# A change to a kernel

A Trainium2 kernel in raw Bass. Each change is traced through the code before it is run; then its result is given, and at the end why.

## The inputs

The reference program's inputs, by name, type and shape:

~~~text
L0_attn_x: float32 [8, 512, 128]
L0_attn_ln_gamma: float32 [128]
L0_attn_ln_beta: float32 [128]
L0_attn_W_in: float32 [128, 512]
L0_attn_conv_w: float32 [256, 1, 4]
L0_attn_conv_b: float32 [256]
L0_attn_A_log: float32 [16]
L0_attn_B_mat: float32 [16, 256]
L0_attn_C_mat: float32 [256, 16]
L0_attn_D_vec: float32 [256]
L0_attn_Wd: float32 [256, 256]
L0_attn_bd: float32 [256]
L0_attn_W_out: float32 [256, 128]
L0_ffn_router_w: float32 [128, 8]
L0_ffn_router_b: float32 [8]
L0_ffn_expert_w: float32 [8, 128, 128]
L0_ffn_expert_b: float32 [8, 128]
L1_attn_w_Q: float32 [128, 128]
L1_attn_w_K: float32 [128, 128]
L1_attn_w_V: float32 [128, 128]
L1_ffn_ew: float32 [6, 3]
L1_ffn_act_w: float32 [6]
L1_ffn_We: float32 [20, 128, 128]
L1_ffn_be: float32 [20, 128]
L1_ffn_Wq: float32 [6, 128, 128]
L1_ffn_Wk: float32 [6, 128, 128]
L1_ffn_Wv: float32 [6, 128, 128]
L1_ffn_Wo: float32 [6, 128, 128]
L1_ffn_ln_g: float32 [128]
L1_ffn_ln_b: float32 [128]
~~~

## The kernel

This version passes the check below. Parts that the changes do not touch are left out, as marked.

~~~python
from contextlib import ExitStack
# ... lines 2 to 8 stand in the diff
P = 128
NB = 8
L = 512
D = 128
NT = L // P
DI = 256
NH = DI // P
NS = 16
KC = 4
NE = 8
NODES = 6
HU = 8
GH = 4
LEAD = 36
COL = 32
# ... lines 24 to 32 stand in the diff
WN = WA + 2 * P + 1
def need(e, sem, value):
    if isinstance(value, int) and value <= 0:
        return
    e.wait_ge(sem, value)
def build(nc, a):
    f = lambda name, shape: nc.dram_tensor(name, shape, F32).ap()
    w_d = f("w_d", (NODES, P, WN))
    dB_d = f("dB_d", (NB, NS, 2, L))
    hs_d = f("hs_d", (NB, NS, L))
    x2T_d, x2_d, x3_d = f("x2T_d", (NB, P, L)), f("x2_d", (NB, P, NT * D)), f("x3_d", (NB, P, NT * D))
    nodes_d = f("nodes_d", (NODES * NB, P, L))
    with ExitStack() as ctx:
        def sb(name, shape, dt=F32):
            return ctx.enter_context(nc.sbuf_tensor(name, shape, dt))
        def sem(name):
            return ctx.enter_context(nc.semaphore(name))
        bank_x = ctx.enter_context(nc.psum_tensor("bank_x", [P, 2, 1024], F32))
# ... lines 51 to 58 stand in the diff
        cvh = sb("cvh", [P, NH, KC + 1])
        gb = sb("gb", [P, 2])
        alog = sb("alog", [P, 1])
        aneg = sb("aneg", [P, 2])
        w_in = sb("w_in", [P, 2 * DI])
        wd = sb("wd", [P, NH, DI])
        w_out = sb("w_out", [P, NH, D])
        woh = sb("woh", [P, NH, D])
        bmt = sb("bmt", [P, NH, NS])
        cmt = sb("cmt", [NS, DI])
        mean_w = sb("mean_w", [P, NS])
        rw = sb("rw", [P, NE])
        rb = sb("rb", [P, NE])
        rank = sb("rank", [P, NE])
        xw = sb("xw", [P, NE * D])
# ... lines 74 to 85 stand in the diff
        o = [0]
        def cut(n):
            o[0] += n
            return at[:, o[0] - n:o[0]]
        st_qk = [cut(WA + 2 * L) for _ in range(2)]
        st_v = [cut(P + L) for _ in range(2)]
# ... lines 92 to 99 stand in the diff
        o2 = [0]
        def cut2(n):
            o2[0] += n
            return atb[:, o2[0] - n:o2[0]]
        vaug = [at[:, o_ * 1024:(o_ + 1) * 1024].rearrange("p (c h m) -> p c h m", c=NT, h=HU) for o_ in (10, 11)]
        assert NT * HU * COL == 1024 and max(o[0], NODES * (PKC + WN + 1)) <= 10 * 1024
        ctx_sb = cut2(L)
        ctxT = cut2(L)
        no_sb = cut2(L)
# ... lines 109 to 117 stand in the diff
        rs = cut2(NT)
        rs0 = cut2(NT)
        mv2 = cut2(NT * 2).rearrange("p (t s) -> p t s", t=NT)
        rs2, rs20 = cut2(NT), cut2(NT)
        stt2 = cut2(NT * 6).rearrange("p (t s) -> p t s", t=NT)
        nT, zn = cut2(L), cut2(L)
        assert o2[0] <= 6144, o2
        w0 = [0]
# ... lines 126 to 160 left out
        bx0, bx1 = bank_x[:, 0, :], bank_x[:, 1, :]
        sec = lambda t, h: t[:, h * 512:(h + 1) * 512]
        s_w = sem("weights_in")
        s_id = sem("identity_ready")
# ... lines 165 to 168 left out
        S = {}
# ... lines 170 to 172 left out
        def before(e, name, b, n=1):
# ... lines 174 to 179 left out
        passed = sem("wait_passed")
# ... lines 181 to 187 left out
        names("f_", "x3_in", "tT_ps", "tT_ev", "mv", "rs", "rs_link", "nm", "z", "mv2", "rs2", "rs2_link", "y", "out", "link", "link2", "plink")
# ... lines 189 to 191 left out
              "x2in", "x3", "x3out", "mv", "rs", "ones")
        class Kind:
            pass
        UC, U = 2 * NB, 2 * NB + NODES * NB
        QC, QU = UC // RING, U // RING
        U_LAST = (NODES - 1) * NB
        kc, kn = Kind(), Kind()
        kc.node, kc.hd, kc.terms, kc.loads_qk, kc.loads_v = False, 8, TERMS_8, 1, 1
# ... lines 200 to 206 stand in the diff
            x = Kind()
            x.q, x.r = q + r // RING, r % RING
            x.u = RING * x.q + x.r
            if isinstance(q, int):
                if not 0 <= x.u < U:
                    return None
                c = kc if x.u < UC else kn
            x.c, x.un = c, x.u - UC
            x.b = 2 * x.q + x.r // 2
            x.half = x.r % 2
            x.turn = x.q - QC * c.node
            return x
        def only(x, node):
            return x if x is not None and x.c.node == node else None
        def units(e, body):
            for r in range(RING):
                body(kc, 0, r)
            with e.Fori(1, QC - 1) as it:
                for r in range(RING):
                    body(kc, it, r)
            for q in (QC - 1, QC):
                for r in range(RING):
                    body(None, q, r)
            with e.Fori(QC + 1, QU - 2) as it:
                for r in range(RING):
                    body(kn, it, r)
            for q in (QU - 2, QU - 1):
                for r in range(RING):
                    body(kn, q, r)
        def final(x):
            if x is None or not isinstance(x.un, int) or x.un < U_LAST:
# ... lines 238 to 245 stand in the diff
        def led(c, q, r, k, i):
# ... lines 247 to 252 stand in the diff
            return (at_(c, q, r), 1) if k == 0 else (at_(c, q, r + 1), 0)
        def read_group(c, q, r, k):
            return at_(c, q, r + 1), k
        def staged(e, body, depth):
            for b in range(depth - 1):
                body(b)
            with e.Fori(depth - 1, NB) as it:
                body(it)
# ... lines 261 to 265 left out
        def _(sp):
# ... lines 267 to 271 left out
            def weights(group, done):
                for dst, src in group:
                    sp.dma_start(dst, src).then_inc(done, 16)
            def row(t, i):
                return t[bass.ds(i, 1)].rearrange("o p n -> (o p) n")
            def when(*waits):
                for x, v in waits:
                    need(sp, x, v)
                    if not isinstance(v, int):
                        sp.sem_inc(passed, 1)
            def tokens(t, i):
                return t[bass.ds(i, 1)].rearrange("o (t p) d -> p (o t) d", p=P)
            def body(b):
# ... lines 285 to 293 left out
                if batch(b):
                    when((S["a_mb_ev"], b + 2))
                    for t, first in ((0, COL), (1, 0)):
                        sp.dma_start(dB_d[bass.ds(b, 1)][:, :, t, :].rearrange("o n l -> (o n) l"),
                                     dbx[first:first + NS, :]).then_inc(S["a_dB_out"], 16)
# ... lines 299 to 304 left out
            def load_qk(x):
                if x is None:
                    return
                t, done = st_qk[x.half], S[f"c_qk{x.half}"]
                when((S["c_kh_ps"], x.u - 1), *[(S["c_qh_ps"], x.un - 1)] * x.c.node)
                if x.c.node:
                    when((S["c_store"], 16 * (x.un + 1)))
                    sp.dma_start(t[:, 0:WA], row(w_d, x.un // NB)[:, 0:WA]).then_inc(done, 16)
                    sp.dma_start(t[:, WA:WA + L], row(nodes_d, x.un)).then_inc(done, 16)
                    sp.dma_start(t[:, WA + L:WA + 2 * L], row(nodes_d, (x.un // 40) * NB + x.un % NB)).then_inc(done, 16)
                else:
                    sp.dma_start(t[:, WA:WA + L], row(x2T_d, x.u // 2)).then_inc(done, 16)
            def load_v(x):
                if x is None:
                    return
                t, done = st_v[x.half], S[f"c_v{x.half}"]
                when((S["c_v_ev"], x.u - 1))
                if x.c.node:
                    when((S["c_store"], 16 * (x.un + 1)))
                    sp.dma_start(t[:, 0:P], row(w_d, x.un // NB)[:, WA:WA + P]).then_inc(done, 16)
                    sp.dma_start(t[:, P:P + L], row(nodes_d, ((x.un // NB + 1) // 2) * NB + x.un % NB)).then_inc(done, 16)
                else:
                    sp.dma_start(t[:, P:P + L], row(x2T_d, x.u // 2)).then_inc(done, 16)
            def load_o(x):
                x = only(x, True)
                if x is None:
                    return
                when((S["c_wo_ev"], x.un - 1))
                sp.dma_start(st_o[x.half], row(w_d, x.un // NB)[:, WA + P:WN]).then_inc(S[f"c_o{x.half}"], 16)
            def stack(x):
                if x is None:
                    return
                n = x.c.np_
# ... lines 338 to 348 stand in the diff
                    return
                when((S["c_store"], 16 * (NB + x.un)), (S["c_wo_ev"], x.un + 1))
                sp.dma_start(row(nodes_d, x.un + NB), no_sb).then_inc(S["c_store"], 16)
            def store_x3(x):
                x = only(x, False)
                if x is None or not x.half:
                    return
                when((S["c_store"], 16 * x.b), (S["c_x3T_ev"], x.b + 1))
# ... lines 357 to 376 left out
            def body(b):
# ... lines 378 to 387 left out
                if isinstance(b, int) and b == NB + 1:
                    sp.wait_ge(S["b_outT"], 16 * (NB - 2) + 1)
                    sp.wait_ge(S["p_out"], 16)
                    load_qk(at_(kc, 0, 0))
                    load_qk(at_(kc, 0, 1))
                    load_v(at_(kc, 0, 0))
                if isinstance(b, int) and b == NB + 2:
                    sp.wait_ge(S["c_ones"], RING)
                    stack(at_(kc, 0, 0))
# ... lines 397 to 404 left out
            load_v(at_(kc, 0, 1))
            load_qk(at_(kc, 0, 2))
            stack(at_(kc, 0, 1))
            load_qk(at_(kc, 0, 3))
            stack(at_(kc, 0, 2))
# ... lines 410 to 420 left out
            load_x3(at_(kn, QU - 1, RING - 1))
            for r in (RING - 2, RING - 1):
                store_out(at_(kn, QU - 1, r))
            sp.wait_ge(S["c_store"], 16 * NODES * NB)
            sp.wait_ge(S["c_x3out"], 16 * NB)
            sp.wait_ge(S["f_out"], 16 * NB)
        @block.gpsimd
        def _(pool):
# ... lines 429 to 435 stand in the diff
            pool.memset(mean_w[:, :], 1.0 / DI).then_inc(s_c, 1)
            pool.memset(cbuf[:, :, 0:KC], 0.0).then_inc(s_c, 1)
            for e_ in range(NE):
# ... lines 439 to 448 stand in the diff
                pool.tensor_tensor(t0, mv_[:, :, 1], eps, ALU.add).then_inc(link[0], 1)
                pool.wait_ge(*link)
                pool.tensor_tensor(t1, t0, half[:, :], ALU.pow).then_inc(done, 1)
            with pool.Fori(0, NB) as b:
                rstd(mva, rsa0, rsa, eps_ln[:, :], (S["a_mv"], b + 2), (S["a_rs_link"], b + 2), S["a_rs"])
# ... lines 454 to 469 stand in the diff
                need(pool, S["c_kf_ev"], x.u + 1)
                pool.sem_inc(passed, 1)
                in_parts(kf, kp_, base, S["c_sp"], 1 if x.c.node else 2)
# ... lines 473 to 479 stand in the diff
                    return
                rstd(mv, rs0, rs, eps_ln[:, :], (S["c_mv"], x.b + 1), (S["c_plink"], x.b + 1), S["c_rs"])
            def body(b):
                b2 = b - 2
                if batch(b2):
                    rstd(mvb, rsb0, rsb, eps_ln[:, :], (S["b_mv2"], b2 + 2), (S["b_rs2_link"], b2 + 2), S["b_rs2"])
                if batch(b):
                    rstd(mva, rsa0, rsa, eps_ln[:, :], (S["b_mv"], b + 2), (S["b_rs_link"], b + 2), S["b_rs"])
                if isinstance(b, int) and b == NB:
# ... lines 489 to 495 stand in the diff
            split(at_(kc, 0, 1))
            split(at_(kc, 0, 2))
            g3, b3 = (lngb[:, j, :].unsqueeze(1).broadcast_to([P, NT, D]) for j in range(2))
            z3, x33 = (t.rearrange("p (t d) -> p t d", t=NT) for t in (zn, x2s))
            def final_sum(x):
                j = final(x)
                if j is None:
                    return
# ... lines 504 to 521 left out
            end = at_(kn, QU - 1, RING - 1)
# ... lines 523 to 525 left out
        def _(act):
# ... lines 527 to 530 left out
            act.activation(aneg[:, 1:2], aneg[:, 0:1], ACT.Copy, scale=-1.0).then_inc(S["r_A"], 1)
            def body(b):
                b0, b1, b2 = b, b - 1, b - 2
                if batch(b0):
                    now(act, "a_hT_ps", b0)
                    before(act, "a_win_ps", b0)
                    act.activation(hT, bank_m[:, :], ACT.Identity, bias=gb[:, 1:2], scale=gb[:, 0:1]).then_inc(S["a_hT_ev"], 1)
# ... lines 538 to 549 left out
                if batch(b0):
                    now(act, "a_win_ps", b0)
                    before(act, "a_yh", b0)
                    act.activation(cbuf[:, :, KC:KC + L], bx0.rearrange("p (h n) -> p h n", h=NH), ACT.Copy).then_inc(S["a_xs_ev"], 1)
                    before(act, "a_xs", b0)
                    act.activation(tg, bx1.rearrange("p (h n) -> p h n", h=NH), ACT.Tanh, scale=0.5).then_inc(S["a_tg"], 1)
                if batch(b2):
                    now(act, "a_mb_ps", b2)
                    before(act, "a_dB_out", b2, 32)
                    act.activation(dbx[0:NS, :], bank_o[0:NS, :], ACT.Copy)
                    act.activation(dbx[COL:COL + NS, :], bank_o[COL:COL + NS, :], ACT.Copy).then_inc(S["a_mb_ev"], 1)
# ... lines 561 to 564 left out
            def ev_qT(x):
# ... lines 566 to 568 left out
                need(act, S["c_qT_ps"], x.un + 1)
                need(act, S["c_wo_ev"], x.un - RING + 1)
                act.activation(q_sb[x.r], bank_m[:, :], ACT.Identity, bias=st_qk[x.half][:, 3 * P:3 * P + 1]).then_inc(S["c_q_ev"], 1)
            def ev_kh(x):
# ... lines 573 to 575 left out
                if x.c.node:
                    need(act, S["c_sp"], 2 * x.u - 1)
                    act.activation(kf, bank_m[:, :], ACT.Identity, bias=st_qk[x.half][:, 3 * P + 1:WA]).then_inc(S["c_kf_ev"], 1)
                else:
                    need(act, S["c_sp"], 2 * x.u)
                    act.activation(kf, bank_m[:, :], ACT.Copy).then_inc(S["c_kf_ev"], 1)
            def ev_qh(x):
# ... lines 583 to 585 left out
                need(act, S["c_qh_ps"], x.un + 1)
                need(act, S["c_sp"], 2 * x.u)
                act.activation(qf, bank_m[:, :], ACT.Copy).then_inc(S["c_qf_ev"], 1)
            def ev_v(x):
                if x is None:
                    return
                need(act, S["c_v_ps"], x.u + 1)
                need(act, S["c_pv_ps"], 4 * (x.u - 2) + 4)
                act.activation(vaug[x.half][:, :, :, 0:x.c.hd],
                               bank_m[:, 0:NT * x.c.np_].rearrange("p (k h m) -> p k h m", k=NT, h=HU), ACT.Copy).then_inc(S["c_v_ev"], 1)
            def ev_m(x, k):
                if x is None:
# ... lines 598 to 607 stand in the diff
                G = 2 * x.u + k
                need(act, S["c_pv_ps"], 2 * G + 2)
                need(act, S["c_ot_ps"], G)
                act.activation(ot_sb, bank_o[:, :], ACT.Copy).then_inc(S["c_pv_ev"], 1)
            def ev_cT(x):
                x = only(x, True)
                if x is None:
                    return
                need(act, S["c_cT_ps"], x.un + 1)
                need(act, S["c_wo_ps"], x.un)
                act.activation(ctxT, bank_m[:, :], ACT.Copy).then_inc(S["c_cT_ev"], 1)
            def ev_x3T(x):
# ... lines 620 to 624 left out
                act.activation(no_sb, bank_m[:, :], ACT.Copy).then_inc(S["c_x3T_ev"], 1)
            def ev_final(x):
# ... lines 627 to 631 left out
                act.activation(nT, bank_m[:, :], ACT.Copy).then_inc(S["f_tT_ev"], 1)
            def exp(x, k, i):
                G = 2 * x.u + k
                kp, h = i // GH, i % GH
                need(act, S["c_st_ps"], 8 * G + i + 1)
                if h == 0:
                    need(act, S["c_pv_ps"], 2 * (G - 1) + kp + 1)
                act.activation(PT[:, kp, h, :, :], bank_x[:, i % 2, :].rearrange("p (c n) -> p c n", c=2),
                               ACT.Exp, scale=x.c.scale).then_inc(S["c_ex"], 1)
            def scale(b, t):
                now(act, "b_e_ps", b, NT, t + 1)
                need(act, S["b_red"], NT * b + t)
                for e_ in range(NE):
                    i = act.activation(scaled[t % 2][:, e_, :], bank_x[:, t % 2, e_ * D:(e_ + 1) * D], ACT.Identity, scale=lgm[:, t, e_:e_ + 1])
                i.then_inc(S["b_sc"], 1)
            def body(b):
                b1, b2 = b - 1, b - 2
                if batch(b1):
                    now(act, "b_xT_ps", b1)
                    before(act, "b_e_ps", b1, NT)
                    act.activation(hT, bank_m[:, :], ACT.Copy).then_inc(S["b_xT_ev"], 1)
                if batch(b2):
                    scale(b2, NT - 1)
                if batch(b1):
# ... lines 656 to 664 left out
                    act.activation(mgT, bank_m[0:NE, :], ACT.Copy).then_inc(S["b_mgT_ev"], 1)
                    scale(b1, 1)
                if batch(b2):
                    now(act, "b_x2T_ps", b2)
                    before(act, "b_outT", b2, 16)
                    act.activation(x2Tw, bank_m[:, :], ACT.Copy).then_inc(S["b_x2T_ev"], 1)
                if batch(b1):
                    scale(b1, 2)
                if isinstance(b, int) and b == NB:
                    ev_kh(at_(kc, 0, 0))
            staged(act, body, 3)
            ev_v(at_(kc, 0, 0))
            ev_kh(at_(kc, 0, 1))
            ev_m(at_(kc, 0, 0), 0)
            ev_kh(at_(kc, 0, 2))
# ... lines 680 to 700 left out
                                ev_kh(only(ahead, True))
                            if i == 7:
                                ev_qh(ahead)
                                ev_x3T(last)
            units(act, body)
            end = at_(kn, QU - 1, RING - 1)
            ev_pv(end, 1)
            ev_cT(end)
# ... lines 709 to 715 stand in the diff
                b0, b1, b2 = b, b - 1, b - 2
                if batch(b0):
                    now(pe, "a_hn", b0)
                    before(pe, "a_hT_ev", b0)
                    for t in range(NT):
                        mm = pe.transpose(bank_m[:, t * P:(t + 1) * P], hn[:, t * P:(t + 1) * P], ident[:, :])
                    mm.then_inc(S["a_hT_ps"], 1)
                    now(pe, "a_hT_ev", b0)
                    before(pe, "a_xs_ev", b0)
                    before(pe, "a_g_ev", b0)
                    for j in range(2 * NH):
                        mm = pe.matmul(sec(bank_x[:, j // NH, :], j % NH), w_in[:, j * P:(j + 1) * P], hT, start=True, stop=True)
# ... lines 728 to 735 left out
                if batch(b1):
                    now(pe, "a_xs", b1)
                    before(pe, "a_z_ev", b1, NH)
                    for h in range(NH):
                        for k in range(NH):
                            mm = pe.matmul(bank_s[:, h, :], wd[:, k, h * P:(h + 1) * P], xs_at(b1, k),
# ... lines 742 to 748 left out
            for c in range(NODES):
                pe.matmul(bx0[:, c * P:(c + 1) * P], wv(c, "WeKT"), wv(c, "WkP"), start=True, stop=True)
                pe.matmul(bx1[:, c * P:(c + 1) * P], wv(c, "WeVT"), wv(c, "Wv"), start=True, stop=True)
                pe.matmul(bank_s[:, 0, c:c + 1], wv(c, "WkP"), vec(c, 1), start=True, stop=True)
                mm = pe.matmul(bank_s[:, 0, NODES + c:NODES + c + 1], wv(c, "Wv"), vec(c, 2), start=True, stop=True)
# ... lines 754 to 764 left out
            def proj_q(x):
# ... lines 766 to 770 left out
                misc(S["c_q_ev"], x.un + 1)
                pe.matmul(bank_m[:, :], t[:, 0:P], t[:, WA:WA + L], start=True, stop=True).then_inc(S["c_qT_ps"], 1)
            def proj_kh(x):
# ... lines 774 to 778 left out
                w, src = (t[:, 2 * P:3 * P], t[:, WA + L:WA + 2 * L]) if x.c.node else (wc[:, x.half, :], t[:, WA:WA + L])
                pe.matmul(bank_m[:, :], w, src, start=True, stop=True).then_inc(S["c_kh_ps"], 1)
            def proj_qh(x):
# ... lines 782 to 784 left out
                need(pe, S["c_q_ev"], x.un + 1)
                misc(S["c_qf_ev"], x.un + 1)
                pe.matmul(bank_m[:, :], st_qk[x.half][:, P:2 * P], q_sb[x.r], start=True, stop=True).then_inc(S["c_qh_ps"], 1)
            def value(x):
# ... lines 789 to 793 left out
                w = t[:, 0:P] if x.c.node else wc[:, 2, x.half * n:(x.half + 1) * n]
                for k in range(NT):
                    mm = pe.matmul(bank_m[:, k * n:(k + 1) * n], t[:, P + k * P:P + (k + 1) * P], w, start=True, stop=True)
                mm.then_inc(S["c_v_ps"], 1)
            def scores(x, k, n):
                if x is None:
                    return
                N = 16 * (2 * x.u + k) + n
# ... lines 802 to 809 stand in the diff
                    return
# ... lines 811 to 827 stand in the diff
                    return
                G = 2 * x.u + k
                j, cols = 2 * step // steps, slice(0, L) if steps == 2 else slice(step % 2 * L // 2, (step % 2 + 1) * L // 2)
                if step == 0:
                    need(pe, S["c_ex"], 8 * G + 4 * kp + 4)
                    if kp == 0:
                        need(pe, S["c_pv_ev"], G)
                        need(pe, S["c_v_ev"], x.u + 1)
                for h in range(GH):
                    mm = pe.matmul(bank_o[COL * h:COL * (h + 1), cols], vaug[x.half][:, 2 * kp + j, GH * k + h, :],
                                   PT[:, kp, h, j, cols], start=(kp == 0 and step == 0),
                                   stop=(kp == 1 and step == steps - 1))
                if step == steps - 1:
                    mm.then_inc(S["c_pv_ps"], 1)
            def turn(x, k):
                if x is None:
                    return
                G = 2 * x.u + k
                need(pe, S["c_pv_ev"], G + 1)
                misc(S["c_ot_ev"], G + 1)
                for t in range(NT):
                    mm = pe.transpose(bank_m[:, t * P:(t + 1) * P], ot_sb[:, t * P:(t + 1) * P], ident[:, :])
                mm.then_inc(S["c_ot_ps"], 1)
            def turn_ctx(x):
# ... lines 852 to 855 left out
                misc(S["c_cT_ev"], x.un + 1)
                for t in range(NT):
                    mm = pe.transpose(bank_m[:, t * P:(t + 1) * P], ctx_sb[:, t * P:(t + 1) * P], ident[:, :])
                mm.then_inc(S["c_cT_ps"], 1)
            def out_proj(x):
# ... lines 861 to 864 left out
                need(pe, S["c_cT_ev"], x.un + 1)
                misc(S["c_wo_ev"], x.un + 1)
                pe.matmul(bank_m[:, :], st_o[x.half][:, 0:P], ctxT, start=True, stop=True).then_inc(S["c_wo_ps"], 1)
            def turn_x3(x):
# ... lines 869 to 873 left out
                for t in range(NT):
                    mm = pe.transpose(bank_m[:, t * P:(t + 1) * P], x3s[:, t * P:(t + 1) * P], ident[:, :])
                mm.then_inc(S["c_x3T_ps"], 1)
            def turn_final(x):
# ... lines 878 to 880 left out
                need(pe, S["c_wo_ev"], x.un + 1)
                misc(S["f_tT_ev"], j + 1)
                for t in range(NT):
                    mm = pe.transpose(bank_m[:, t * P:(t + 1) * P], no_sb[:, t * P:(t + 1) * P], ident[:, :])
                mm.then_inc(S["f_tT_ps"], 1)
            def experts(b, t):
                need(pe, S["b_sc"], NT * b + t)
                for j in range(2):
                    mm = pe.matmul(sec(bank_x[:, t % 2, :], j), hT[:, t * P:(t + 1) * P], xw[:, j * 512:(j + 1) * 512],
                                   start=True, stop=True)
                mm.then_inc(S["b_e_ps"], 1)
            def states(b, h):
                pe.matmul(bank_s[:, h, :], cmt[:, h * P:(h + 1) * P], hsb, start=True, stop=True).then_inc(S["b_c_ps"], 1)
            def body(b):
                b0, b1, b2 = b, b - 1, b - 2
                if batch(b1):
                    now(pe, "b_x1", b1)
                    need(pe, S["b_x2T_ev"], b1)
                    for t in range(NT):
                        mm = pe.transpose(bank_m[:, t * P:(t + 1) * P], hn[:, t * P:(t + 1) * P], ident[:, :])
# ... lines 901 to 906 left out
                if batch(b1):
                    now(pe, "b_xT_ev", b1)
                    for t in range(NT):
                        mm = pe.matmul(bank_m[:, t * NE:(t + 1) * NE], hT[:, t * P:(t + 1) * P], rw[:, :], start=True, stop=True)
# ... lines 911 to 916 left out
                if batch(b1):
                    now(pe, "b_mg", b1)
                    for t in range(NT):
                        mm = pe.transpose(bank_m[0:NE, t * P:(t + 1) * P], lgm[:, t, :], ident[:, :])
# ... lines 921 to 929 left out
                if batch(b1):
                    experts(b1, 2)
                    now(pe, "b_mgT_ev", b1)
                    for t in range(NT):
                        mm = pe.matmul(bank_s[:, 0, t * P:(t + 1) * P], mgT[:, t * P:(t + 1) * P], xb[:, :], start=True, stop=True)
                    mm.then_inc(S["b_yb_ps"], 1)
                if batch(b2):
# ... lines 937 to 941 left out
                    for t in range(NT):
                        mm = pe.transpose(bank_m[:, t * P:(t + 1) * P], x2w[:, t * P:(t + 1) * P], ident[:, :])
# ... lines 944 to 946 left out
                if isinstance(b, int) and b == NB:
                    reader[0] = (S["b_x2T_ev"], NB)
                    proj_kh(at_(kc, 0, 0))
            staged(pe, body, 3)
            pe.wait_ge(S["c_ones"], RING)
            value(at_(kc, 0, 0))
            proj_kh(at_(kc, 0, 1))
            for n in range(16):
                scores(at_(kc, 0, 0), 0, n)
            maxima(at_(kc, 0, 0), 0)
            for n in range(16):
                scores(at_(kc, 0, 0), 1, n)
            proj_kh(at_(kc, 0, 2))
            for n in range(4):
                scores(at_(kc, 0, 1), 0, n)
            def ring_reader(c, q):
                return (S["c_qf_ev"], RING * q + 3 - UC) if c.node else (S["c_ot_ev"], 2 * RING * q - 1)
            def body(c, q, r):
# ... lines 965 to 969 left out
                for k in range(2):
                    for i in range(8):
# ... lines 972 to 979 left out
                        if i == paced(x, 3, 5):
                            turn(*((last, 1) if k == 0 else (x, 0)))
# ... lines 982 to 999 left out
                if in_loop and r == RING - 1:
                    reader[0] = ring_reader(c, QU - 2 if c.node else QC - 1)
            units(pe, body)
            end = at_(kn, QU - 1, RING - 1)
            for step in range(2):
                output(end, 1, 1, step, 2)
            turn(end, 1)
# ... lines 1007 to 1010 left out
        def _(dve):
# ... lines 1012 to 1015 left out
            def stats(src, st_, mv_, link, base, done):
                for t in range(NT):
                    dve.bn_stats(st_[:, t, :], src[:, t * D:(t + 1) * D]).then_inc(link, 1)
                need(dve, link, base + NT)
                dve.sem_inc(passed, 1)
                for t in range(NT):
                    i = dve.bn_aggr(mv_[:, t, :], st_[:, t, :])
                i.then_inc(done, 1)
            def normalise(dst, src, mv_, rs_, done):
                for t in range(NT):
                    i = dve.tensor_scalar(dst[:, t * D:(t + 1) * D], src[:, t * D:(t + 1) * D], mv_[:, t, 0:1], rs_[:, t:t + 1],
                                          ALU.subtract, ALU.mult)
                i.then_inc(done, 1)
            class Links:
# ... lines 1030 to 1035 left out
                def base(self):
                    return self.per * self.b + 1 + self.n
                def wait(self, back=0):
                    dve.wait_ge(self.sem, self.base() - back)
# ... lines 1040 to 1043 left out
            def body(b):
# ... lines 1045 to 1067 left out
                if batch(b1):
                    now(dve, "a_z_ps", b1)
                    before(dve, "a_mb_ps", b1)
                    for h in range(NH):
                        dve.tensor_scalar(rl[:, h, :], bank_s[:, h, :], cv[:, h, KC + 2:KC + 3], None, ALU.add).then_inc(S["a_z_ev"], 1)
# ... lines 1073 to 1094 left out
            for c in range(NODES):
# ... lines 1096 to 1100 left out
                dve.tensor_scalar(po[:, 3 * P + 1:WA], bank_s[:, 0, c:c + 1], vec(c, 4), None, ALU.mult)
                dve.tensor_scalar(po[:, WA:WA + P], bx1[:, c * P:(c + 1) * P], vec(c, 5), None, ALU.mult)
                dve.tensor_scalar(bv_sb[:, c:c + 1], bank_s[:, 0, NODES + c:NODES + c + 1], vec(c, 5), None, ALU.mult)
# ... lines 1104 to 1107 left out
            def body(b):
                b0, b1, b2 = b, b - 1, b - 2
                A, B, C = Links("b_link", 2 + 1 + NT, b0), Links("b_link2", 7, b1), Links("b_link3", 1 + NT, b2)
                if batch(b1):
                    now(dve, "b_lg_ps", b1)
                    B.count(dve.tensor_tensor(lg, bank_m[:, 0:NT * NE].rearrange("p (t e) -> p t e", t=NT),
                                              rb[:, :].unsqueeze(1).broadcast_to([P, NT, NE]), ALU.add))
                    B.wait()
                    B.count(dve.tensor_reduce(mx, lg, AX.X, ALU.max))
# ... lines 1117 to 1130 left out
                if batch(b1):
# ... lines 1132 to 1134 left out
                    B.count(dve.tensor_reduce(fm, lgm, AX.X, ALU.max))
# ... lines 1136 to 1145 left out
                if batch(b2):
                    C.wait()
                    stats(tg[:, 1, :], sta, mvb, C.sem, C.base(), S["b_mv2"])
                if batch(b1):
                    expert_sum(b1, 0)
                if batch(b0):
# ... lines 1152 to 1156 left out
                    stats(tg[:, 0, :], sta, mva, A.sem, A.base(), S["b_mv"])
# ... lines 1158 to 1162 left out
                if batch(b1):
# ... lines 1164 to 1166 left out
                    dve.tensor_tensor(tg[:, 1, :], bank_s[:, 0, :], hn, ALU.add).then_inc(S["b_acc"], 1)
# ... lines 1168 to 1174 left out
            def with_d(b, h, A):
                now(dve, "b_c_ps", b, 2, h + 1)
                A.count(dve.scalar_tensor_tensor(yh[:, h, :], xs_all[:, bass.ds((b * NH + h) * L, L)], cv[:, h, KC + 1:KC + 2],
                                                 bank_s[:, h, :], ALU.mult, ALU.add))
            def expert_sum(b, t):
                now(dve, "b_sc", b, NT, t + 1)
                dve.tensor_reduce(esum[:, t * D:(t + 1) * D], scaled[t % 2].rearrange("p e d -> p d e"), AX.X, ALU.add).then_inc(S["b_red"], 1)
            staged(dve, body, 3)
            def reduce(x, k, n):
# ... lines 1184 to 1206 stand in the diff
                    return
                G = 2 * x.u + k
                w = GH * x.c.hd
                if step == 0:
                    need(dve, S["c_ot_ps"], G + 1)
                    dve.reciprocal(rec, o4[:, :, :, x.c.hd]).then_inc(S["c_sum"], 1)
                    return
                if x.c.node and k == 0:
                    need(dve, S["c_cT_ps"], x.un)
                first = k * w if x.c.node else x.half * 2 * w + k * w
                dst = ctx_sb.rearrange("p (t m) -> p t m", t=NT)[:, :, first:first + w]
                need(dve, S["c_sum"], G + 1)
                dve.tensor_tensor(dst.rearrange("p t (h m) -> p t h m", h=GH), o4[:, :, :, 0:x.c.hd],
                                  rec.unsqueeze(3).broadcast_to([P, NT, GH, x.c.hd]), ALU.mult).then_inc(S["c_ot_ev"], 1)
            def node_out(x):
# ... lines 1222 to 1224 left out
                need(dve, S["c_wo_ps"], x.un + 1)
                if final(x):
                    need(dve, S["f_tT_ps"], final(x))
                else:
                    need(dve, S["c_store"], 16 * (NB + x.un))
                dve.scalar_tensor_tensor(no_sb, bank_m[:, :], st_o[x.half][:, P:P + 1], q_sb[x.r], ALU.add, ALU.add).then_inc(S["c_wo_ev"], 1)
            def residual(x, step):
# ... lines 1232 to 1234 left out
                if step == 0:
# ... lines 1236 to 1238 left out
                if step == 1:
                    need(dve, S["c_xlink"], (NT + 1) * x.b + 1)
                    stats(ctx_sb, stt, mv, S["c_xlink"], (NT + 1) * x.b + 1, S["c_mv"])
                if step == 2:
# ... lines 1243 to 1246 left out
            def final_norm(x, step):
# ... lines 1248 to 1250 left out
                if step == 0:
                    need(dve, S["f_tT_ev"], j + 1)
                    stats(nT, stt, mv, S["f_link"], NT * j, S["f_mv"])
                if step == 1:
                    need(dve, S["f_rs"], j + 1)
                    need(dve, S["f_y"], j)
                    normalise(zn, nT, mv, rs, S["f_nm"])
                if step == 2:
                    need(dve, S["f_z"], j + 1)
                    stats(zn, stt2, mv2, S["f_link2"], NT * j, S["f_mv2"])
                if step == 3:
                    need(dve, S["f_rs2"], j + 1)
                    need(dve, S["f_out"], 16 * j)
# ... lines 1264 to 1274 stand in the diff
            def body(c, q, r):
                x, last = at_(c, q, r), at_(c, q, r - 1)
                for k in range(2):
                    for i in range(8):
                        for j, group in enumerate(led(c, q, r, k, i)):
# ... lines 1280 to 1287 stand in the diff
                            residual(last, 1)
                            node_out(last)
                        if (k, i) == (1, 3):
                            residual(last, 2)
                            final_norm(last, 0)
                        if (k, i) == (1, 5):
                            final_norm(last, 1)
                        if (k, i) == (0, 1):
# ... lines 1296 to 1299 left out
            end, last = at_(kn, QU - 1, RING - 1), at_(kn, QU - 1, RING - 2)
            final_norm(last, 2)
            for step in range(2):
                divide(end, 1, step)
            final_norm(last, 3)
            node_out(end)
            for step in range(4):
                final_norm(end, step)
def kernel(**inputs):
    import numpy as np
    import concourse.bacc as bacc
    from concourse.bass_utils import run_bass_kernel_spmd
    i = {k: np.asarray(v) for k, v in inputs.items()}
# ... lines 1313 to 1319 stand in the diff
    zero = np.zeros((P, NH, 1), np.float32)
    conv = i["L0_attn_conv_w"].reshape(NH, P, KC).transpose(1, 0, 2)
    cv = np.concatenate([conv, col(i["L0_attn_conv_b"]), col(i["L0_attn_D_vec"]), col(i["L0_attn_bd"]), zero], 2)
    pk, first = [], 0
    We, be = i["L1_ffn_We"], i["L1_ffn_be"]
    for c in range(NODES):
        n = min(c + 1, 5)
        eq, ek, ev = first + n - 1, first, first + n // 2
        first += n
        pk.append(np.concatenate([
            We[eq], dims_first(i["L1_ffn_Wq"][c], HU), We[ek].T, dims_first(i["L1_ffn_Wk"][c], HU), We[ev].T,
            i["L1_ffn_Wv"][c], i["L1_ffn_Wo"][c], be[eq][:, None], be[ek][:, None], be[ev][:, None],
            rows(i["L1_ffn_ew"][c]), rows(i["L1_ffn_act_w"][c:c + 1])], 1))
    arrays = {
# ... lines 1334 to 1336 left out
        "rw": i["L0_ffn_router_w"], "rb": rows(i["L0_ffn_router_b"]),
        "xw": i["L0_ffn_expert_w"].transpose(1, 0, 2).reshape(D, NE * D), "xb": i["L0_ffn_expert_b"],
        "wckq": wckq, "wcv": i["L1_attn_w_V"],
        "lng": rows(i["L1_ffn_ln_g"]), "lnb": rows(i["L1_ffn_ln_b"]), "pk": np.stack(pk),
# ... lines 1341 to 1348 left out
~~~

## The check

Each version is built for the chip and then run in the instruction-level simulator with its race detector on. The run must end, and the outputs must be finite and agree with the reference within bounds. A version can fail by a data race, a semaphore race, a deadlock, NaN or inf, wrong values, a read of memory that it has not written, or a refusal by the build. The simulator fills memory that was never written with NaN and refuses most reads of bytes that still belong to an earlier tile. The race detector takes semaphore waits and drains, with what follows from them, as order. Queue order serves between TensorE's matmuls and transposes, except in the row-tile case below; on another engine it does not order a compute instruction's write after an earlier compute instruction's read, whatever the distance. It also counts as data races, when nothing orders them, two engines on one PSUM bank and 32-partition quadrant, reads included; two matmuls from different row tiles of one tiling mode into one bank and quadrant; and two Pool instructions in which different Q7 cores both read or both write the same 16 partitions, the cores being counted from each operand's start partition. A wait on an engine's compute instruction covers its earlier compute instructions. Most reads of SBUF or PSUM bytes last written under another tensor's name are refused, padding included.

## Change 1, to the kernel above

~~~diff
--- before.py
+++ after.py
@@ -2,7 +2,7 @@
 import concourse.bass as bass
 from concourse import mybir
 F32 = mybir.dt.float32
-BF16 = mybir.dt.bfloat16
+F32R = mybir.dt.float32r
 ACT = mybir.ActivationFunctionType
 ALU = mybir.AluOpType
 AX = mybir.AxisListType
@@ -24,9 +24,10 @@
 RING = 4
 EPS_LN = 1e-5
 EPS_NODE = 1e-6
-TERMS_16 = [(0, 0), (0, 1), (0, 2), (1, 0), (1, 1), (2, 0)]
-TERMS_8 = [(a, b) for a in range(3) for b in range(3)]
-TWO_ONES = 1.00193786621093750
+TERMS_16 = [(0, 0), (0, 1), (1, 0)]
+TERMS_8 = [(a, b) for a in range(2) for b in range(2)]
+HALF = P // 2
+PAIRS = HU // 2
 PK = ["WeQ", "WqP", "WeKT", "WkP", "WeVT", "Wv", "Wo"]
 PKC = len(PK) * P + 3 + 4
 WA = 3 * P + 2
@@ -51,8 +52,11 @@
         bank_s = ctx.enter_context(nc.psum_tensor("bank_s", [P, 2, 512], F32))
         bank_o = ctx.enter_context(nc.psum_tensor("bank_o", [P, 512], F32))
         bank_m = ctx.enter_context(nc.psum_tensor("bank_m", [P, 512], F32))
+        arena = -(-nc.sbuf_base // 32) * 32
+        big = sb("big", [P, 30 * 1024])
+        qst = nc.alloc_sbuf_tensor_at("qst", [P, RING, PAIRS, L], F32R, offset=arena)
+        kst = nc.alloc_sbuf_tensor_at("kst", [P, RING, PAIRS, L], F32R, offset=arena + RING * PAIRS * L * 4)
         ident = sb("ident", [P, P])
-        identb = sb("identb", [P, P], BF16)
         half = sb("half", [P, NT])
         eps_ln, eps_node = sb("eps_ln", [P, NT]), sb("eps_node", [P, NT])
         cv = sb("cv", [P, NH, KC + 4])
@@ -74,12 +78,8 @@
         xb = sb("xb", [NE, D])
         wc = sb("wc", [P, 3, P])
         lngb = sb("lngb", [P, 2, D])
-        big = sb("big", [P, 30 * 1024])
         xs_all = big[:, 0:8192]
         sg_all = big[:, 8192:16384]
-        qst = big[:, 0:8192].bitcast(BF16).rearrange("p (u h n) -> p u h n", u=RING, h=HU)
-        kst = big[:, 8192:16384].bitcast(BF16).rearrange("p (u h n) -> p u h n", u=RING, h=HU)
-        kst_f = big[:, 8192:16384].rearrange("p (u n) -> p u n", u=RING)
         PT = big[:, 16384:24576].rearrange("p (k h c n) -> p k h c n", k=2, h=GH, c=2)
         wk = big[:, 16384:30720]
         at = sb("at", [P, 15 * 1024])
@@ -92,8 +92,8 @@
         st_o = [cut(P + 2)[:, 0:P + 1] for _ in range(2)]
         q_sb = [cut(L) for _ in range(RING)]
         qf, kf = cut(L), cut(L)
-        qp = cut(3 * L // 2).bitcast(BF16).rearrange("p (t n) -> p t n", t=3)
-        kp_ = cut(3 * L // 2).bitcast(BF16).rearrange("p (t n) -> p t n", t=3)
+        qp = cut(2 * L).bitcast(F32R).rearrange("p (t n) -> p t n", t=2)
+        kp_ = cut(2 * L).bitcast(F32R).rearrange("p (t n) -> p t n", t=2)
         ot_sb = cut(L)
         assert o[0] <= 15 * 1024, o
         atb = big[:, 24576:30720]
@@ -109,9 +109,9 @@
         x2s = cut2(L)
         x3s = cut2(L)
         nm = cut2(32).rearrange("p (g n) -> p g n", g=2)
-        mr = cut2(16)
-        mp = cut2(24).bitcast(BF16)
-        mT = cut2(64).bitcast(BF16)
+        mp = cut2(32)
+        mp_r = mp.bitcast(F32R).rearrange("p (f s n) -> p f s n", f=2, s=2)
+        mT = cut2(P).bitcast(F32R)
         rec = cut2(16).rearrange("p (t h) -> p t h", t=NT)
         stt = cut2(NT * 6).rearrange("p (t s) -> p t s", t=NT)
         mv = cut2(NT * 2).rearrange("p (t s) -> p t s", t=NT)
@@ -200,7 +200,7 @@
         kn.node, kn.hd, kn.terms, kn.loads_qk, kn.loads_v = True, 16, TERMS_16, 3, 2
         for c in (kc, kn):
             c.R = len(c.terms) * c.hd
-            c.R3 = c.R + 3
+            c.RM = c.R + 2
             c.np_ = HU * c.hd
             c.scale = float(c.hd) ** -0.5
         def at_(c, q, r):
@@ -238,8 +238,8 @@
                 return None
             return x.un - U_LAST
         def stacked(x):
-            n = 16 * 2 * len(x.c.terms) * (x.turn + 1)
-            return n + 16 * 2 * len(kc.terms) * QC if x.c.node else n
+            n = 16 * 4 * len(x.c.terms) * (x.turn + 1)
+            return n + 16 * 4 * len(kc.terms) * QC if x.c.node else n
         def loaded(x, n_node, n_first=1):
             n = 2 * x.turn + x.r // 2 + 1
             return 16 * (n_node * n + n_first * 2 * QC) if x.c.node else 16 * n_first * n
@@ -247,6 +247,10 @@
             for j in range(2):
                 n = LEAD + 16 * k + 2 * i + j
                 yield at_(c, q, r + n // 32), n // 16 % 2, n % 16
+        def head_of(k, j):
+            return GH * k // 2 + j // 2, j % 2
+        def tile_of(n):
+            return n // 2 % GH ^ 1, 2 * (n // 8) + n % 2
         def paced(x, node, first):
             return node if x.c.node else first
         def led_group(c, q, r, k):
@@ -338,11 +342,15 @@
                 done = S[f"c_stk{x.r}"]
                 k_parts, q_parts = (kp_, qp) if x.c.node else (kp_[0:n], kp_[n:2 * n])
                 when((S["c_ex"], 16 * (x.u - RING + 1)), (S["c_sp"], 2 * x.u + 1))
+                def rows(to, of, i, part):
+                    for f in range(2):
+                        first = f * HALF + i * x.c.hd
+                        sp.dma_start(to[first:first + x.c.hd, x.r, :, :], of[f * n // 2:(f + 1) * n // 2, part, :]).then_inc(done, 16)
                 for i, (_, part) in enumerate(x.c.terms):
-                    sp.dma_start(kst[i * x.c.hd:(i + 1) * x.c.hd, x.r, :, :], k_parts[0:n, part, :]).then_inc(done, 16)
+                    rows(kst, k_parts, i, part)
                 when((S["c_sp"], 2 * x.u + 2))
                 for i, (part, _) in enumerate(x.c.terms):
-                    sp.dma_start(qst[i * x.c.hd:(i + 1) * x.c.hd, x.r, :, :], q_parts[0:n, part, :]).then_inc(done, 16)
+                    rows(qst, q_parts, i, part)
             def store(x):
                 x = only(x, True)
                 if x is None or final(x) is not None:
@@ -429,7 +437,6 @@
             for x in credit:
                 pool.sem_inc(x, 1)
             pool.memset(ident[:, :], 0.0).then_inc(s_id, 1)
-            pool.memset(identb[:, :], 0.0).then_inc(s_id, 1)
             pool.memset(half[:, :], -0.5).then_inc(s_c, 1)
             pool.memset(eps_ln[:, :], EPS_LN).then_inc(s_c, 1)
             pool.memset(eps_node[:, :], EPS_NODE).then_inc(s_c, 1)
@@ -439,10 +446,9 @@
                 pool.memset(rank[:, e_:e_ + 1], float(NE - e_)).then_inc(s_c, 1)
             for j in range(2):
                 pool.memset(vaug[j], 1.0).then_inc(s_c, 1)
-            pool.wait_ge(s_id, 2)
-            for m in (ident, identb):
-                pool.affine_select(out=m[:, :], in_=m[:, :], compare_op=ALU.not_equal, fill=1.0, base=0,
-                                   pattern=[[-1, P]], channel_multiplier=1).then_inc(s_id, 1)
+            pool.wait_ge(s_id, 1)
+            pool.affine_select(out=ident[:, :], in_=ident[:, :], compare_op=ALU.not_equal, fill=1.0, base=0,
+                               pattern=[[-1, P]], channel_multiplier=1).then_inc(s_id, 1)
             pool.wait_ge(s_c, 7 + NE)
             def rstd(mv_, t0, t1, eps, ready, link, done):
                 pool.wait_ge(*ready)
@@ -454,16 +460,11 @@
             def in_parts(src, dst, base, done, n):
                 pool.tensor_copy(dst[:, 0, :], src).then_inc(S["c_pool"], 1)
                 need(pool, S["c_pool"], base + 1)
-                pool.tensor_tensor(src, src, dst[:, 0, :], ALU.subtract).then_inc(S["c_pool"], 1)
-                need(pool, S["c_pool"], base + 2)
-                pool.sem_inc(passed, 1)
-                pool.tensor_copy(dst[:, 1, :], src).then_inc(S["c_pool"], 1)
-                need(pool, S["c_pool"], base + 3)
-                pool.tensor_tensor(dst[:, 2, :], src, dst[:, 1, :], ALU.subtract).then_inc(done, n)
+                pool.tensor_tensor(dst[:, 1, :], src, dst[:, 0, :], ALU.subtract).then_inc(done, n)
             def split(x):
                 if x is None:
                     return
-                base = 3 * UC + 6 * x.un if x.c.node else 3 * x.u
+                base = UC + 2 * x.un if x.c.node else x.u
                 before_ = at_(x.c, x.q, x.r - 1)
                 if before_ is not None:
                     need(pool, S[f"c_stk{before_.r}"], stacked(before_))
@@ -473,7 +474,7 @@
                 if x.c.node:
                     need(pool, S["c_qf_ev"], x.un + 1)
                     pool.sem_inc(passed, 1)
-                    in_parts(qf, qp, base + 3, S["c_sp"], 1)
+                    in_parts(qf, qp, base + 1, S["c_sp"], 1)
             def residual_rstd(x):
                 x = only(x, False)
                 if x is None or not x.half:
@@ -489,7 +490,7 @@
                     pool.wait_ge(S["b_y"], NB + 1)
                     pool.wait_ge(S["b_rs2"], NB)
                     for r in range(RING):
-                        pool.memset(kst_f[64:P, r, :], TWO_ONES).then_inc(S["c_ones"], 1)
+                        pool.memset(kst[:, r, :, :], 1.0).then_inc(S["c_ones"], 1)
                         pool.wait_ge(S["c_ones"], r + 1)
                     split(at_(kc, 0, 0))
             staged(pool, body, 3)
@@ -598,10 +599,12 @@
                     return
                 G = 2 * x.u + k
                 need(act, S["c_mT_ps"], G + 1)
-                need(act, S["c_m_dma"], 16 * G)
-                act.activation(mT[0:48, :], bank_m[0:48, 0:P], ACT.Copy).then_inc(S["c_mT_ev"], 1)
+                need(act, S["c_m_dma"], 32 * G)
+                act.activation(mT[0:32, :], bank_m[0:32, 0:P], ACT.Copy).then_inc(S["c_mT_ev"], 1)
                 need(act, S["c_mT_ev"], G + 1)
-                act.dma_start(qst[x.c.R:x.c.R3, x.r, GH * k:GH * k + GH, :], mT[0:48, :]).then_inc(S["c_m_dma"], 16)
+                for f in range(2):
+                    act.dma_start(qst[f * HALF + x.c.R:f * HALF + x.c.RM, x.r, GH // 2 * k:GH // 2 * (k + 1), :],
+                                  mT[16 * f:16 * (f + 1), :]).then_inc(S["c_m_dma"], 16)
             def ev_pv(x, k):
                 if x is None:
                     return
@@ -709,7 +712,7 @@
             ev_final(end)
         @block.tensor
         def _(pe):
-            pe.wait_ge(s_id, 4)
+            pe.wait_ge(s_id, 2)
             pe.wait_ge(s_w, 16 * N_W)
             xs_at = lambda b, h: xs_all[:, bass.ds((b * NH + h) * L, L)]
             def body(b):
@@ -802,8 +805,10 @@
                 if k == 0 and n == 0:
                     need(pe, S[f"c_stk{x.r}"], stacked(x))
                 need(pe, S["c_red"], N - 1)
-                h, t = GH * k + n // NT, n % NT
-                pe.matmul(bank_s[:, n % 2, :], qst[0:x.c.R, x.r, h, t * P:(t + 1) * P], kst[0:x.c.R, x.r, h, :],
+                j, t = tile_of(n)
+                h, f = head_of(k, j)
+                rows = slice(f * HALF, f * HALF + x.c.R)
+                pe.matmul(bank_s[:, n % 2, :], qst[rows, x.r, h, t * P:(t + 1) * P], kst[rows, x.r, h, :],
                           start=True, stop=True).then_inc(S["c_s_ps"], 1)
             def maxima(x, k):
                 if x is None:
@@ -811,17 +816,19 @@
                 G = 2 * x.u + k
                 need(pe, S["c_nm_ok"], G + 1)
                 misc(S["c_mT_ev"], G + 1)
-                pe.matmul(bank_m[0:48, 0:P], mp[:, 0:48], identb[:, :], start=True, stop=True).then_inc(S["c_mT_ps"], 1)
+                pe.transpose(bank_m[0:32, 0:P], mp[:, 0:32], ident[:, :]).then_inc(S["c_mT_ps"], 1)
             def scoresT(x, k, i):
                 G = 2 * x.u + k
-                kp, h = i // GH, GH * k + i % GH
+                kp = i // GH
+                h, f = head_of(k, i % GH)
+                rows = slice(f * HALF, f * HALF + x.c.RM)
                 if i == 0:
-                    need(pe, S["c_m_dma"], 16 * (G + 1))
+                    need(pe, S["c_m_dma"], 32 * (G + 1))
                 need(pe, S["c_ex"], 8 * G + i - 1)
                 for j in range(2):
                     kc_ = 2 * kp + j
-                    mm = pe.matmul(sec(bank_x[:, i % 2, :], j), kst[0:x.c.R3, x.r, h, kc_ * P:(kc_ + 1) * P],
-                                   qst[0:x.c.R3, x.r, h, :], start=True, stop=True)
+                    mm = pe.matmul(sec(bank_x[:, i % 2, :], j), kst[rows, x.r, h, kc_ * P:(kc_ + 1) * P],
+                                   qst[rows, x.r, h, :], start=True, stop=True)
                 mm.then_inc(S["c_st_ps"], 1)
             def output(x, k, kp, step, steps):
                 if x is None or not 0 <= step < steps:
@@ -1184,23 +1191,21 @@
                 if x is None:
                     return
                 need(dve, S["c_s_ps"], 16 * (2 * x.u + k) + n + 1)
-                dve.tensor_reduce(nm[:, k, n:n + 1], bank_s[:, n % 2, :], AX.X, ALU.max, negate=True).then_inc(S["c_red"], 1)
+                j, t = tile_of(n)
+                at_n = j % 2 * 8 + j // 2 * NT + t
+                dve.tensor_reduce(nm[:, k, at_n:at_n + 1], bank_s[:, n % 2, :], AX.X, ALU.max, negate=True).then_inc(S["c_red"], 1)
             def parts(x, k, step):
                 if x is None:
                     return
                 G = 2 * x.u + k
+                of = nm[:, k, :].rearrange("p (f n) -> p f n", f=2)
                 if step == 0:
                     need(dve, S["c_red"], 16 * G + 16)
                     need(dve, S["c_mT_ps"], G)
-                    dve.tensor_copy(mp[:, 0:16], nm[:, k, :]).then_inc(S["c_link"], 1)
-                else:
-                    need(dve, S["c_link"], 3 * G + step)
+                    dve.tensor_copy(mp_r[:, :, 0, :], of).then_inc(S["c_link"], 1)
                 if step == 1:
-                    dve.tensor_tensor(mr, nm[:, k, :], mp[:, 0:16], ALU.subtract).then_inc(S["c_link"], 1)
-                if step == 2:
-                    dve.tensor_copy(mp[:, 16:32], mr).then_inc(S["c_link"], 1)
-                if step == 3:
-                    dve.tensor_tensor(mp[:, 32:48], mr, mp[:, 16:32], ALU.subtract).then_inc(S["c_nm_ok"], 1)
+                    need(dve, S["c_link"], G + 1)
+                    dve.tensor_tensor(mp_r[:, :, 1, :], of, mp_r[:, :, 0, :], ALU.subtract).then_inc(S["c_nm_ok"], 1)
             o4 = bank_m[:, :].rearrange("p (t h m) -> p t h m", t=NT, h=GH)
             def divide(x, k, step):
                 if x is None:
@@ -1264,11 +1269,11 @@
                     normalise(x3s, zn, mv2, rs2, S["f_y"])
             for n in range(16):
                 reduce(at_(kc, 0, 0), 0, n)
-            for step in range(4):
+            for step in range(2):
                 parts(at_(kc, 0, 0), 0, step)
             for n in range(16):
                 reduce(at_(kc, 0, 0), 1, n)
-            for step in range(4):
+            for step in range(2):
                 parts(at_(kc, 0, 0), 1, step)
             for n in range(4):
                 reduce(at_(kc, 0, 1), 0, n)
@@ -1280,8 +1285,8 @@
                             if i == paced(x, 4, 6):
                                 divide(*((last, 1) if k == 0 else (x, 0)), j)
                             reduce(*group)
-                            if i in (6, 7):
-                                parts(*read_group(c, q, r, k), 2 * (i - 6) + j)
+                            if i == 6:
+                                parts(*read_group(c, q, r, k), j)
                         if (k, i) == (0, paced(x, 5, 7)):
                             residual(last, 0)
                         if (k, i) == (1, 0):
@@ -1313,7 +1318,7 @@
     rows = lambda v: np.ascontiguousarray(np.broadcast_to(v, (P,) + v.shape))
     blocks = lambda w: np.ascontiguousarray(w.reshape(NH, P, -1).transpose(1, 0, 2))
     def dims_first(w, heads):
-        return w.reshape(P, heads, -1).transpose(0, 2, 1).reshape(P, -1)
+        return w.reshape(P, heads // 2, 2, -1).transpose(0, 2, 3, 1).reshape(P, -1)
     wckq = np.stack([np.concatenate([dims_first(i["L1_attn_w_" + w][:, h * 64:(h + 1) * 64], HU) for w in "KQ"], 1)
                      for h in range(2)], 1)
     col = lambda v: v.reshape(NH, P).T[:, :, None]
~~~

### Trace

1. The hunks, in diff order.
- BF16 becomes F32R.
- The term lists shrink to 3 (node) and 4 (first). HALF = 64 and PAIRS = 4 are new.
- `big` is allocated first, and `qst` and `kst` become named F32R tensors laid over it. `identb` and `kst_f` go.
- `qp` and `kp_` become 2L words each. `mr` goes; `mp` and `mT` are resized, and `mp_r` is new.
- `R3` becomes `RM = R + 2`, and `stacked` uses 4 per term.
- `head_of` and `tile_of` are new. `stack` issues two DMAs per term and operand.
- `s_id` counts change, and the ones memset covers all partitions. `in_parts` has 2 instructions, with new `c_pool` bases.
- `ev_m` issues two DMAs on `c_m_dma`, 32 per G. `scores` and `scoresT` use half-array row slices, and `maxima` becomes a transpose.
- `reduce` writes permuted `nm` columns and `parts` has 2 steps. Host `dims_first` is permuted.

2. Space and overlay. `qst` takes 4·4·512·4 = 32768 bytes per partition, which is `big[:, 0:8192]`; `kst` covers 8192:16384, and `PT` starts at 16384. In `at`: 2·1410 = 2820, +1280 = 4100, +260 = 4360, +2048 = 6408, +1024 = 7432, +2048 = 9480, +512 = 9992. That is below 10240, where `vaug` begins. In `atb`: seven rows of 512 make 3584, plus 32, 160 and about 100 more, far under 6144. The named overlays begin at `nc.sbuf_base` rounded to 32, and `big` is the next allocation. The total is nearly unchanged.

3. Who writes `qst` and `kst` under those names? `scores` reads rows f·64 to f·64+R of both, which `rows(kst, ...)` and `rows(qst, ...)` write. `scoresT` reads two more rows. In `kst` they come from `pool.memset(kst[:, r, :, :], 1.0)`, in `qst` from the DMA in `ev_m`. R is 32 for the first kind and 48 for nodes. First-kind stacks touch rows 0–31 and 64–95, and node stacks rows 0–47 and 64–111, so rows 48, 49, 112 and 113 stay ones. No read meets bytes last written as `big`.

4. Does the wider memset meet old readers of `sg_all`? It stands after `pool.wait_ge(S["b_y"], NB + 1)` and the `b_rs2` wait, and its columns are those of the former memset. SP stacks only after `c_ones` reaches RING. Partitions 0–63 of those columns were overwritten by DMAs behind the same waits before. Closed.

5. DMA shapes in `stack`. First kind: n = 64, f = 0 reads source partitions 0–31 and writes [8, 4, 512]. Host columns are ordered (f, d, pair), so source row d·4+pair lands at row d, pair. Node: 64 partitions go to [16, 4, 512]. Head = 2·pair + f. `head_of(k, j)` gives pair 2k + j//2 and f = j%2, hence head 4k + j, the one `output` takes from `vaug`. The bias columns follow the same permuted `WkP`.

6. Semaphore counts. Each stack issues 2·2·terms DMAs: 16·4·4 = 256 for the first kind and 192 for nodes, and `stacked` gives the same with 256·QC as the node base. `c_pool`: u = 0 needs 1, u = 15 needs 16, node un = 0 needs 17 and then 18, un = 1 needs 19 and 20. One increment per `in_parts` matches. `s_id` goes to 1, then 2, and PE waits for 2. `s_c` still gets 7 + NE.

7. Can `in_parts` overwrite `dst[:, 0, :]` while the previous `tensor_tensor` reads it? Pool queue order would not serve. `split` waits for `stacked(before_)`; those DMAs were issued after `c_sp`, which that `tensor_tensor` raises. The chain orders it. `kf` reuse is covered by `c_sp` at 2u−1 (node) or 2u. The removed `passed` increment went with a removed wait.

8. Maxima layout. `tile_of`: n = 0 gives (1, 0), n = 1 (1, 1), n = 2 (0, 0), n = 8 (1, 2), n = 15 (2, 3); all 16 pairs occur once. The `nm` column is f·8 + (j//2)·4 + t. `mp` holds (f, s, 8), so transposed row 16f + 8s + 4·(j//2) + t. DMA f takes 16 rows of 128 into [2, 2, 512]: row s, head, column t·128+p. Correct.

9. `parts` and `mT`. Step 0 waits for `c_mT_ps` ≥ G, so the transpose of G−1 has read `mp`; `c_link` rises once per G and step 1 waits G+1. With LEAD 36, at i = 6, k = 0 the groups are 48 and 49, so all 16 reductions of the previous group are issued. The next write of those `nm` columns is a full 16 positions after the last reduction. The exact place of the in-loop `maxima` call is in omitted lines; it waits `c_nm_ok`, now raised earlier. `mT` is rewritten only after `c_m_dma` ≥ 32G, both DMAs complete. The Trainium skill's DMA page says only the full count proves landing, and here each wait is for the full total.

10. Row tiles now differ: f = 0 starts at partition 0, f = 1 at 64. The Trainium skill's PSUM page says different row tiles may not write one bank and quadrant together. In `scoresT` the bank pair goes by i%2 and f is also i%2, so each bank sees one row tile. In `scores`, bank n%2 sees f = 1 at n = 0 and f = 0 at n = 2. But `need(pe, S["c_red"], N - 1)` demands reduction N−2, which itself waited for matmul N−2. Adjacent N use different banks. The conflict is closed by that wait.

11. Slot reuse. `stack` waits `c_ex` ≥ 16(u−3), so every `scoresT` of unit u−4 is done. For u = 16 the node rows cover old maxima rows 32–33, whose DMA that `scoresT` had waited for.

12. Operands. Both sides of each score matmul are F32R, and every producer (Pool copies, memset, ACT copy, DMAs) writes F32R without a DMA cast. The transpose reads F32 `mp` with F32 `ident`. Whether a Pool memset accepts F32R, the Trainium skill does not say. Precision: two parts each, dropping only low·low for nodes; a small maximum error cancels in the division by the sum.

13. No printed line yields a fault. The riskiest new access is alternating row tiles in `bank_s`, closed by `need(pe, S["c_red"], N - 1)`. The remaining doubt is a build refusal over F32R or the overlay. The forecast is a pass.

Verdict before the run: it passes the check (chance of passing: 77 in 100).

### Result

The version was refused by the build.

~~~text
ValueError: only gpsimd can initiate dmas that cast (dtypes that differ, or float32r to float32r), but attempted to cast in_=AP(tensor=SBTensorHandle(name='at', shape=VecI64([128, 15360]), dtype=dt.float32r, base_partition=0, manual_sbuf_range=None, manual_base_name=None, donated_from=None), offset=8456, ap=[[15360, 32], [1, 512]], const_val=None, runtime_checks=(), dep_tracking_offset=None) to out=AP(tensor=SBTensorHandle(name='kst_50', shape=VecI64([128, 4, 4, 512]), dtype=dt.float32r, base_partition=0, manual_sbuf_range=(49280, 82048), manual_base_name='kst', donated_from=None), offset=0, ap=[[8192, 8], [512, 4], [1, 512]], const_val=None, runtime_checks=(), dep_tracking_offset=None)
  line 266, in staged: body(b)
  line 404, in body: stack(at_(kc, 0, 0))
  line 350, in stack: rows(kst, k_parts, i, part)
  line 348, in rows: sp.dma_start(to[first:first + x.c.hd, x.r, :, :], of[f * n // 2:(f + 1) * n // 2, part, :]).then_inc(done, 16)
~~~

## Trying a fix

The build refuses a DMA issued from SP in `rows`, first reached by `stack(at_(kc, 0, 0))`. Its source is `kp_`, 32 partitions of 512 words of `at` viewed as float32r; its destination is `kst`, [8, 4, 512], also float32r. Equal dtypes do not help: the Trainium skill's DMA page says that a float32r source is read as float32, so a float32r destination always casts, and only GpSimd may issue that. Step 12 of the trace took these DMAs for cast-free. The change set it off by retyping `kp_`, `qp`, `qst` and `kst`. The values are already float32r when `in_parts` writes them, so a plain copy must move the bytes: both sides viewed as `F32`. The two DMAs in `ev_m`, from `mT` to `qst` on ACT, have the same slip. Moving them to Pool would disturb its queue.

~~~diff
--- before.py
+++ after.py
@@ -346,5 +346,6 @@
                     for f in range(2):
                         first = f * HALF + i * x.c.hd
-                        sp.dma_start(to[first:first + x.c.hd, x.r, :, :], of[f * n // 2:(f + 1) * n // 2, part, :]).then_inc(done, 16)
+                        sp.dma_start(to[first:first + x.c.hd, x.r, :, :].bitcast(F32),
+                                     of[f * n // 2:(f + 1) * n // 2, part, :].bitcast(F32)).then_inc(done, 16)
                 for i, (_, part) in enumerate(x.c.terms):
                     rows(kst, k_parts, i, part)
@@ -604,6 +605,6 @@
                 need(act, S["c_mT_ev"], G + 1)
                 for f in range(2):
-                    act.dma_start(qst[f * HALF + x.c.R:f * HALF + x.c.RM, x.r, GH // 2 * k:GH // 2 * (k + 1), :],
-                                  mT[16 * f:16 * (f + 1), :]).then_inc(S["c_m_dma"], 16)
+                    act.dma_start(qst[f * HALF + x.c.R:f * HALF + x.c.RM, x.r, GH // 2 * k:GH // 2 * (k + 1), :].bitcast(F32),
+                                  mT[16 * f:16 * (f + 1), :].bitcast(F32)).then_inc(S["c_m_dma"], 16)
             def ev_pv(x, k):
                 if x is None:
~~~

With float32 on both sides neither SP nor ACT issues a casting DMA. Addresses, sizes and semaphore counts stay, and the copied words were rounded by the Pool and ACT writes. The main risk is a further refusal that this one hid: the build may want float32r matmul operands written as float32r, while `qst` and `kst` now receive float32 copies. The overlay, the float32r memset and the two row tiles have also not yet been run. A pass is more likely than not. Chance of passing: 64 in 100.

The patched version was refused by the build.

~~~text
AssertionError: memset: ap has dtype dt.float32r, which MEMSET cannot write (the compiler back end fails NEFF generation with NCC_IXCG864, an ISA check); memset a float32 bitcast of the access pattern instead, ap.bitcast(dt.float32), which fills it with the constant's float32 bits (a float32r matmul truncates the low 12 mantissa bits of whatever the tile holds)
  line 436, in build: @block.gpsimd
  line 497, in _: staged(pool, body, 3)
  line 266, in staged: body(b)
  line 494, in body: pool.memset(kst[:, r, :, :], 1.0).then_inc(S["c_ones"], 1)
~~~

### A second try, on top of the first

The first try closed its fault: SP's stack DMAs now build, and the build stops later, in the `gpsimd` block, at a refusal that the first one hid. In `body` under `staged(pool, body, 3)`, `pool.memset(kst[:, r, :, :], 1.0)` writes through a float32r view, which MEMSET cannot encode. Change 1 set this off: the former memset filled the float32 view `kst_f`, while `kst` is now a float32r tensor. Step 12 left exactly this question open. The repair is the one that the message names, a float32 bitcast of the same pattern. The constant 1.0 has no low mantissa bits to lose, so the matmul reads exactly 1.0. The tensor's name, the bytes and the four `c_ones` increments stay. The other printed memsets write float32 tiles.

~~~diff
--- before.py
+++ after.py
@@ -492,5 +492,5 @@
                     pool.wait_ge(S["b_rs2"], NB)
                     for r in range(RING):
-                        pool.memset(kst[:, r, :, :], 1.0).then_inc(S["c_ones"], 1)
+                        pool.memset(kst[:, r, :, :].bitcast(F32), 1.0).then_inc(S["c_ones"], 1)
                         pool.wait_ge(S["c_ones"], r + 1)
                     split(at_(kc, 0, 0))
~~~

The memset now writes float32 ones over the same bytes of `kst`, under the same name and with the same counts, so the refusal is closed. The message speaks of a float32r matmul truncating whatever the tile holds, which makes a refusal over float32 copies less likely. What remains is a later refusal on ACT, PE or DVE, and the untried run: the two row tiles, the overlay and the two-part precision. The traced waits favour a pass. Chance of passing: 72 in 100.

The patched version passed the check.

The pass confirms both repairs together: plain 4-byte DMA copies and a float32 fill of `kst`; the patched version was not run on a chip. The patch cures both refusals for the check, adds no wait, and gives up neither an overlap nor a part of the change. No run tested the `ev_m` hunk alone, so its need rests on the rule. No run shows whether the source-side bitcasts are needed: the message counts differing dtypes as a cast, but a float32r source is read as float32. The printed code shows no other place to mend.

## Why change 1 failed

The deciding rule is in the build's message and, as the Trainium skill's DMA page says, covers any float32r destination; a cast belongs to SWDGE. Before the change these DMAs had BF16 on both sides, so SP and ACT issued plain copies.

The second refusal has its own rule, from the second message: MEMSET cannot write a float32r pattern.

On a chip. The build refuses this version, so no program exists and nothing reaches a chip.

The trace in hindsight. Step 12 went wrong with "every producer (Pool copies, memset, ACT copy, DMAs) writes F32R without a DMA cast". It assumed that equal dtypes on both sides mean no cast.

The printed code gave what the first fault needed: `F32R` in `alloc_sbuf_tensor_at`, `.bitcast(F32R)` on `qp`, `kp_` and `mT`, and `sp.dma_start` and `act.dma_start` between them. Step 5 walked the shapes of the `stack` DMAs and never asked about dtype.

Step 13's "No printed line yields a fault" is therefore false. Step 12 counted the memset among the F32R writers and then doubted whether Pool accepts it; that doubt was sound, and the second run confirmed it. Step 3 relied on the same memset for the ones rows.

The deciding numbers of step 2 (9992 words in `at`), step 6 (256 and 192 per stack, `c_pool` at 17 to 20) and step 8 (the `tile_of` values) hold. So does the row-tile wait in step 10.

To carry over. When a change retypes SBUF buffers to float32r, check each DMA into them for its issuing engine and each memset of them: a float32r destination counts as a cast even from a float32r source, SP or ACT may not issue it, and MEMSET cannot write through a float32r view; a float32 bitcast of the access patterns avoids both.
